# A change to a kernel

A Trainium2 kernel in raw Bass. Each change is traced through the code before it is run; then its result is given, and at the end why.

## The inputs

From the reference program:

~~~python
kernel_name = 'mk_conv_attn_hybrid_d2_conv_nchw384_r4_ec6125'
~~~

The reference program's inputs, by name, type and shape:

~~~text
x: float32 [16, 96, 16, 16]
L0_conv_weight_coord: float32 [1, 4, 2]
L0_conv_radius: float32 [1, 4, 1, 1]
L0_conv_weights: float32 [1, 96, 4]
L1_attn_w_attn: float32 [96, 288]
L1_attn_w_proj: float32 [96, 96]
L1_ffn_W1: float32 [384, 96]
L1_ffn_b1: float32 [384]
L1_ffn_W2: float32 [96, 384]
L1_ffn_b2: float32 [96]
~~~

## The kernel

This version passes the check below. Parts that the changes do not touch are left out, as marked.

~~~python
from contextlib import ExitStack
import numpy as np
import concourse.bass as bass
from concourse import mybir
F32 = mybir.dt.float32
BF16 = mybir.dt.bfloat16
ALU = mybir.AluOpType
ACT = mybir.ActivationFunctionType
AX = mybir.AxisListType
ds = bass.ds
P = 128
B, C, SIDE = 16, 96, 16
T = SIDE * SIDE
NT = T // P
HEADS = 6
HD = C // HEADS
KSIZE = 11
POINTS = 4
PAIRS = B // 2
HID = 4 * C
HC = HID // P
QGROUPS = 5
GB = B // QGROUPS
GT = GB * T
FIRST = 2 * T
SPANS = [slice(0, FIRST), slice(FIRST, GT)]
TILES = [range(0, FIRST // P), range(FIRST // P, GT // P)]
GN_GROUP = 3
W1_ROWS = HID // QGROUPS
W2_ROWS = C // QGROUPS
GN_EPS, LN_EPS, Q_EPS, QB = 1e-5, 1e-5, 1e-5, 128.0
NEG = -1e30
# ... lines 33 to 38 stand in the diff
def shape_constants():
# ... lines 40 to 58 left out
    return np.ascontiguousarray(np.concatenate([a.astype(np.float32) for a in parts], axis=1))
N_GRID = SIDE + NT * SIDE
# ... lines 61 to 67 stand in the diff
        def sb(name, shape, dt=F32):
# ... lines 69 to 75 stand in the diff
        toep = sb("toep", [P, POINTS, NT, SIDE, SIDE])
        cst = sb("cst", [P, N_CONST])
        wc_bc = sb("wc_bc", [P, POINTS * 2])
        rad_bc = sb("rad_bc", [P, POINTS])
        cw_bc = sb("cw_bc", [P, POINTS, C])
        grid_t = sb("grid_t", [P, POINTS, N_GRID])
        grid_n = sb("grid_n", [P, POINTS, N_GRID])
        nrinv = sb("nrinv", [P, 2, POINTS])
        ident = sb("ident", [P, P])
        ident16 = sb("ident16", [P, P], BF16)
        mask = sb("mask", [P, P])
        mask16 = sb("mask16", [P, P], BF16)
        ones = sb("ones", [P, P])
        ones16 = sb("ones16", [RING * HEADS, T], BF16)
        mhalf = sb("mhalf", [P, B * NT])
        gn_st = sb("gn_st", [C, B, 6])
        gn_mv = sb("gn_mv", [C, B, 2])
# ... lines 93 to 102 left out
        wa = sb("wa", [C, 3 * C])
        wp = sb("wp", [C, C])
        centre = sb("centre", [C, C])
# ... lines 106 to 109 left out
        rest_ring = sb("rest_ring", [C, 2, 2, T])
# ... lines 111 to 113 left out
        x_all = stack[0:C, :, :, :, :].rearrange("p r h s n -> p (r h s n)").bitcast(F32)[:, 0:B * T]
# ... lines 115 to 121 stand in the diff
        rsum = sb("rsum", [P, NT * HEADS])
        o_norm = sb("o_norm", [P, NT, C])
        ot_ring = sb("ot_ring", [C, 2, T])
        ln2_st = sb("ln2_st", [P, B * NT, 6])
        ln2_mean = sb("ln2_mean", [P, B * NT])
# ... lines 127 to 135 stand in the diff
        b2_s = sb("b2_s", [C, 1])
# ... lines 137 to 146 left out
        parts_v = parts[0:C, :].rearrange("c (b s k n) -> c (b s) k n", b=B, s=2, k=3)
# ... lines 148 to 150 left out
        x2t_ring = wide[0:C + 1, 2 * n_h:2 * n_h + 2 * GT].rearrange("p (s n) -> p s n", s=2)
        y2_ring = wide[0:C, 2 * n_h + 2 * GT:2 * n_h + 4 * GT].rearrange("p (s n) -> p s n", s=2)
        flat = xs_ring[:, :, :, :, :, :].rearrange("p s q t b c -> p (s q t b c)")
        out_ring = flat[0:C, 0:2 * GT].rearrange("p (s n) -> p s n", s=2)
# ... lines 155 to 172 stand in the diff
        s_gshift = sem("s_gshift")
        s_same = sem("s_same")
        s_ropet = sem("s_ropet")
        s_gsq = sem("s_gsq")
        s_gvar = sem("s_gvar")
        s_grid = sem("s_grid")
# ... lines 179 to 182 left out
        s_gst = sem("s_gst")
        s_gmv = sem("s_gmv")
# ... lines 185 to 192 stand in the diff
        s_wcen = sem("s_wcen")
        s_wsign = sem("s_wsign")
        s_wready = sem("s_wready")
# ... lines 196 to 198 left out
        s_cv = sem("s_cv")
        s_tok = sem("s_tok")
# ... lines 201 to 215 left out
        s_rest = sem("s_rest")
        s_p1 = sem("s_p1")
# ... lines 218 to 234 left out
        s_ontc = sem("s_ontc")
        s_proj = sem("s_proj")
        s_res = sem("s_res")
# ... lines 238 to 274 left out
        def gn_sums(k, moment):
# ... lines 276 to 281 stand in the diff
            if isinstance(count, int) and count <= 0:
                return
            eng.wait_ge(semaphore, count)
        def run(step, start, last):
            for n in range(start, last):
# ... lines 287 to 311 stand in the diff
                sp.wait_ge(s_p0, b + 1)
                sp.wait_ge(s_p1, b + 1)
                sp.wait_ge(s_p2, b + 1)
                wait(sp, s_sk, HEADS * (b - RING + 1))
                for r, (kp, qp) in enumerate(SLOTS):
                    q_part = parts[0:C, ds((b * 6 + qp) * T, T)]
                    src = bass.AP(q_part.tensor, q_part.offset, [q_part.ap[0], [(3 + kp - qp) * T, 2], [1, T]])
                    dst = stack[r * HD:(r + 1) * HD, slot, :, :, :].rearrange("d h s n -> d (h s n)")
                    sp.dma_start(dst, src).then_inc(s_stack[slot], 16)
# ... lines 321 to 392 left out
            def step_a(i, n0):
                if n0 >= 1:
                    ln_rstds(i, n0 - 1)
                if n0 == 1:
                    gn_rstds(2)
                if n0 >= 2:
                    sines(i, n0 - 2, 0)
                if n0 >= 3:
                    third(i, n0 - 3, 1)
                if n0 >= 2:
                    sines(i, n0 - 2, 1)
                    third(i, n0 - 2, 0)
# ... lines 405 to 471 left out
        @block.scalar
# ... lines 473 to 484 stand in the diff
                j, s = n0 + 2 * i, n0 % 2
                wait(act, s_xnt, j - 1)
                for u in range(2):
                    b = 2 * j + u
                    last = nc.scalar.activation(xn_ring[:, s, u, :],
                                                x_all[:, ds(b, 1), :].rearrange("c o n -> c (o n)"), ACT.Identity,
                                                bias=gn_shift[:, ds(b, 1)], scale=gn_rstd[:, ds(b, 1)])
                last.then_inc(s_xn, 1)
# ... lines 493 to 504 left out
            def first_parts(i, n0, u):
                b = 2 * (n0 + 2 * i) + u
# ... lines 507 to 512 stand in the diff
                wait(act, s_xlt, q - 1)
# ... lines 514 to 518 left out
            def ln_out(i, n0):
# ... lines 520 to 522 left out
                nc.scalar.copy(lt_ring[:, n0 % 2, :], bank[0:C, 4, :]).then_inc(s_lt, 1)
            def step_a(i, n0):
                j = n0 + 2 * i
                if n0 >= 2:
# ... lines 527 to 532 stand in the diff
                    act.wait_ge(s_gshift, 3)
                if n0 + 2 < PAIRS and n0 >= 1:
# ... lines 535 to 549 stand in the diff
                    qkv_out(i, n0 - 1, 0)
# ... lines 551 to 569 stand in the diff
                if b >= 2:
                    act.wait_ge(s_mrow[(b - 2) % RING], 16 * NT * ((b - 2) // RING + 1))
                nc.scalar.copy(nmax_t[:, b % 2, :], bank[0:NT * HEADS, 2 if b < 2 else 5, 3 * P:4 * P]).then_inc(s_mtc, 1)
            def exps(b, hp):
                for h in (2 * hp, 2 * hp + 1):
                    act.wait_ge(s_sk, HEADS * b + h + 1)
                    wait(act, s_pv, b - 1)
                    nc.scalar.activation(pt_ring[:, b % 2, h, :], bank[:, 3 + h % 2, 0:T + P], ACT.Exp,
                                         scale=float(HD) ** -0.5).then_inc(s_exp, 1)
# ... lines 579 to 585 stand in the diff
            def sums_out(b):
                act.wait_ge(s_pv, b + 1)
                wait(act, s_otr, b - 1)
# ... lines 589 to 606 stand in the diff
                if n in (2, 3):
                    first_parts(0, PAIRS - 1, n - 2)
            def channel_major(g, part):
                act.wait_ge(s_x2t, 2 * g + part + 1)
                wait(act, s_f1, 2 * HC * (g - 1))
                n = SPANS[part].stop - SPANS[part].start
                nc.scalar.copy(x2t_ring[0:C, g % 2, SPANS[part]], bank[0:C, x2_bank(g, part), 0:n]).then_inc(s_x2c, 1)
            def gelu(g, part):
# ... lines 615 to 618 left out
                for k, chunks in enumerate(pieces):
                    act.wait_ge(s_clip1, 2 - part if g == 0 else 2 * g + (1 if g < QGROUPS - 1 else HC) * part + k + 1)
# ... lines 621 to 628 left out
# ... lines 629 to 642 stand in the diff
            exps(0, 2)
# ... lines 644 to 666 left out
# ... lines 667 to 672 stand in the diff
            for k, cols in enumerate((slice(0, SIDE), slice(SIDE, N_GRID))):
                n = cols.stop - cols.start
                last = nc.vector.tensor_tensor(
# ... lines 676 to 696 stand in the diff
                nc.vector.tensor_scalar(gn_mean[:, cols], gn_sums(k, 0), 1.0 / GN_GROUP, None,
                                        ALU.mult).then_inc(s_gnsteps, 1)
                dve.wait_ge(s_gnsteps, 3 * k + 1)
                nc.vector.tensor_tensor(gn_tmp[:, 0, cols], gn_mv[:, cols, 0], gn_mean[:, cols],
                                        ALU.subtract).then_inc(s_gnsteps, 1)
                dve.wait_ge(s_gnsteps, 3 * k + 2)
                nc.vector.tensor_tensor(gn_tmp[:, 1, cols], gn_tmp[:, 0, cols], gn_tmp[:, 0, cols],
                                        ALU.mult).then_inc(s_gnsteps, 1)
                dve.wait_ge(s_gnsteps, 3 * k + 3)
                nc.vector.tensor_tensor(gn_tmp[:, 0, cols], gn_tmp[:, 1, cols], gn_mv[:, cols, 1],
                                        ALU.add).then_inc(s_gsq, 1)
            def gn_vars(k):
                cols = GN_COLS[k]
# ... lines 710 to 727 stand in the diff
                gy = grid_t[:, p, SIDE:N_GRID].unsqueeze(2).broadcast_to([P, NT * SIDE, SIDE])
                nc.vector.tensor_tensor(toep[:, p].rearrange("p t y x -> p (t y) x"), gx, gy,
                                        ALU.add).then_inc(s_cone, 1)
            def gn_shifts(k):
                cols = GN_COLS[k]
                dve.wait_ge(s_grstd, k + 1)
                nc.vector.scalar_tensor_tensor(gn_shift[:, cols], gn_mean[:, cols], -1.0, gn_rstd[:, cols],
                                               ALU.mult, ALU.mult).then_inc(s_gshift, 1)
            def weigh(i, n0):
                j, s = n0 + 2 * i, n0 % 2
                dve.wait_ge(s_xnt, j + 1)
                wait(dve, s_cv, j - 1)
                src = bank[:, s, 0:NT * 2 * C].rearrange("p (k c) -> p k c", c=C)
                for p in range(POINTS):
                    w = cw_bc[:, p, :].unsqueeze(1).broadcast_to([P, NT * 2, C])
# ... lines 743 to 759 stand in the diff
                wait(dve, s_rope, b - 1)
                nc.vector.tensor_tensor(rc_ring[:, u, :], qk_ring[:, u, :], cst[:, O_COS:O_COS + N_ROPE],
                                        ALU.mult).then_inc(s_rcos, 1)
            def second_parts(i, n0, u):
                b = 2 * (n0 + 2 * i) + u
                dve.wait_ge(s_p0, b + 1)
# ... lines 766 to 773 stand in the diff
                for t in range(4):
                    last = nc.vector.bn_stats(ln_st[:, s, t, :], tok[:, ds(2 * q + t // 2, 1), t % 2, :]
# ... lines 776 to 782 left out
                nc.vector.tensor_scalar(ln_var[:, s, :], ln_mv[:, s, :, 1], LN_EPS, None, ALU.add).then_inc(s_lnvar, 1)
            def rotate(i, n0, u):
# ... lines 785 to 788 left out
                nc.vector.tensor_tensor(qr_ring[:, u, :].rearrange("p (k d h) -> p k d h", h=HEADS, d=HD),
                                        rc_ring[:, u, :].rearrange("p (k h d) -> p k d h", h=HEADS, d=HD),
                                        rs_ring[:, u, :].rearrange("p (k h d) -> p k d h", h=HEADS, d=HD),
# ... lines 792 to 799 stand in the diff
                v1 = w1_b[0:C, 0:QGROUPS * W1_ROWS].rearrange("c (g r) -> c g r", g=QGROUPS)
                nc.vector.tensor_tensor(v1, v1, w_mean[0:C, 0, :].unsqueeze(2).broadcast_to([C, QGROUPS, W1_ROWS]),
                                        ALU.subtract).then_inc(s_wcen, 1)
            def centre_w2():
                for k in range(HC):
                    v2 = w2_b[:, k, 0:QGROUPS * W2_ROWS].rearrange("p (g r) -> p g r", g=QGROUPS)
                    last = nc.vector.tensor_tensor(
                        v2, v2, w_mean[:, 1, :].unsqueeze(2).broadcast_to([P, QGROUPS, W2_ROWS]), ALU.subtract)
# ... lines 808 to 813 stand in the diff
                if n0 >= 3:
# ... lines 815 to 860 stand in the diff
# ... lines 861 to 866 left out
            def second_stats(k):
                cols = LN2_COLS[k]
                even, odd = ln2_st[:, cols, 1], ln2_st[:, cols, 4]
                dve.wait_ge(s_l2st, cols.stop // NT)
# ... lines 871 to 900 left out
            def step_b(n):
# ... lines 902 to 907 left out
                if n == 0:
                    second_parts(0, PAIRS - 2, 1)
                if n in (1, 2):
# ... lines 911 to 923 stand in the diff
# ... lines 924 to 926 left out
# ... lines 927 to 932 stand in the diff
# ... lines 933 to 1090 left out
            scaled_output(g, 1)
# ... lines 1092 to 1098 stand in the diff
                nc.tensor.matmul(gn_sums(k, 0), same, gn_mv[:, cols, 0], start=True, stop=True).then_inc(s_gps, 1)
            def gn_var_sums(k):
                cols = GN_COLS[k]
# ... lines 1102 to 1110 stand in the diff
                wait(pe, s_xs, j - 1)
                for t in range(NT):
                    for u in range(2):
                        k = 2 * t + u
                        last = nc.tensor.transpose(bank[:, s, k * C:(k + 1) * C], xn_ring[:, s, u, t * P:(t + 1) * P],
                                                   ident[0:C, 0:C])
                last.then_inc(s_xnt, 1)
            def convolve(i, n0, t, k):
                s = n0 % 2
# ... lines 1120 to 1132 stand in the diff
                wait(pe, s_rest, b)
# ... lines 1134 to 1149 left out
            def transpose_ln(i, n0):
                pe.wait_ge(s_xl, n0 + 2 * i + 1)
                wait(pe, s_lt, n0 + 2 * i)
                for t in range(4):
# ... lines 1154 to 1196 stand in the diff
                    transpose_ln(i, n0 - 1)
                convolve(i, n0, 1, 1).then_inc(s_cv, 1)
                if n0 >= 2:
# ... lines 1200 to 1219 stand in the diff
                if g == 0:
                    pe.wait_ge(s_stack[slot], 16 * len(SLOTS) * (b // RING + 1))
                wait(pe, s_max, 2 * b + g)
                for h in range(3 * g, 3 * g + 3):
                    if h == 2 and b in (1, 2):
                        pe.wait_ge(s_mtc, b)
                    for t in range(NT):
# ... lines 1227 to 1230 left out
                        last = nc.tensor.matmul(bank[:, h % 3, first + t * P:first + size], ident16[:], mask16[:],
                                                start=False, stop=True)
                    last.then_inc(s_sq, 1)
# ... lines 1234 to 1250 stand in the diff
                                     stack[0:KROWS + 1, slot, h, 0, P:T], start=True, stop=True).then_inc(s_sk, 1)
            def transpose_max(b):
                pe.wait_ge(s_max, 2 * (b + 1))
                wait(pe, s_mtc, b)
                if b == 2:
                    pe.wait_ge(s_qk, B)
                    pe.wait_ge(s_vc, B)
                if b >= 4:
                    pe.wait_ge(s_on, b - 3)
                nc.tensor.transpose(bank[0:NT * HEADS, 2 if b < 2 else 5, 3 * P:4 * P], nmax[:, b % 2, :],
                                    ident[:]).then_inc(s_mt, 1)
# ... lines 1262 to 1311 left out
            def first_product(g, part, k):
# ... lines 1313 to 1317 left out
                if part == 0:
                    dst = bank[:, k, :]
                else:
                    dst = bank[:, (0, 2)[k // 2] if g == 0 else 3 + k // 2, (k % 2) * T:(k % 2 + 1) * T]
                nc.tensor.matmul(dst, w1_b[:, k * P:(k + 1) * P], x2t_ring[:, g % 2, SPANS[part]],
                                 start=True, stop=True).then_inc(s_f1, 1)
            def hidden_row(g):
                pe.wait_ge(s_gm1, g + 1)
                dst = bank[0:1, 4, T:T + P] if g else bank[0:1, 5, 3 * P:4 * P]
                nc.tensor.transpose(dst, gmax1[:, 0:1], ident[:]).then_inc(s_row1, 1)
            def hidden_all(g):
                pe.wait_ge(s_top1, g + 1)
                dst = bank[:, 4, T:T + 1] if g else bank[:, 5, 3 * P:3 * P + 1]
                nc.tensor.matmul(dst, ones[0:1, :], top1[:], start=True, stop=True).then_inc(s_all1, 1)
            def step_b(n):
# ... lines 1333 to 1352 stand in the diff
                    pe.wait_ge(s_on, B - 2)
                    pe.wait_ge(s_mtc, B)
                    hidden_row(0)
# ... lines 1356 to 1365 stand in the diff
                    hidden_all(0)
# ... lines 1367 to 1370 left out
                if n == 14:
# ... lines 1372 to 1374 left out
                    first_product(0, 0, 0)
# ... lines 1376 to 1382 stand in the diff
            project_qkv(0, n - 2, 1)
            pe.wait_ge(s_id16, 1)
            pe.wait_ge(s_kones, 16)
            pe.wait_ge(s_tok, n)
# ... lines 1387 to 1406 left out
            pe.wait_ge(s_tok, PAIRS)
            pe.wait_ge(s_lt, PAIRS)
# ... lines 1409 to 1411 left out
            scores_k(0, 1)
# ... lines 1413 to 1420 stand in the diff
                if k == 0:
# ... lines 1422 to 1426 left out
                else:
                    pe.wait_ge(s_h, 2 * g + (1, 2, 3, 4, 4, 5)[HC * part + k])
# ... lines 1429 to 1513 left out
            for t in range(NT):
                last = nc.tensor.transpose(bank[0:C, 4, t * P:(t + 1) * P], tok[:, B - 1, t, :], ident[:])
# ... lines 1516 to 1522 stand in the diff
    import concourse.bacc as _bacc
    from concourse import mybir as _mybir
    from concourse.bass_utils import run_bass_kernel_spmd as _run
# ... lines 1526 to 1532 stand in the diff
# ... lines 1533 to 1538 left out
~~~

## The check

Each version is built for the chip and then run in the instruction-level simulator with its race detector on. The run must end, and the outputs must be finite and agree with the reference within bounds. A version can fail by a data race, a semaphore race, a deadlock, NaN or inf, wrong values, a read of memory that it has not written, or a refusal by the build. The simulator fills memory that was never written with NaN and refuses most reads of bytes that still belong to an earlier tile. The race detector takes semaphore waits and drains, with what follows from them, as order. Queue order serves between TensorE's matmuls and transposes, except in the row-tile case below; on another engine it does not order a compute instruction's write after an earlier compute instruction's read, whatever the distance. It also counts as data races, when nothing orders them, two engines on one PSUM bank and 32-partition quadrant, reads included; two matmuls from different row tiles of one tiling mode into one bank and quadrant; and two Pool instructions in which different Q7 cores both read or both write the same 16 partitions, the cores being counted from each operand's start partition. A wait on an engine's compute instruction covers its earlier compute instructions. Most reads of SBUF or PSUM bytes last written under another tensor's name are refused, padding included.

## Change 1, to the kernel above

~~~diff
--- before.py
+++ after.py
@@ -33,6 +33,7 @@
 SLOTS = [(0, 0), (0, 1), (0, 2), (1, 0), (1, 1), (2, 0)]
 KROWS = len(SLOTS) * HD
 GN_COLS = [slice(0, 4), slice(4, 8), slice(8, B)]
+X_LOADS = [slice(0, 2), slice(2, 4), slice(4, 8), slice(8, 12), slice(12, B)]
 LN2_COLS = [slice(g * GB * NT, min(g + 2, QGROUPS) * GB * NT) for g in range(0, QGROUPS, 2)]
 RING = 6
 FIRST_ORDER = [(5, 4, 6), (4, 5, 6, 2, 3), (1, 2, 3, 5, 6)]
@@ -61,7 +62,7 @@
 N_ROPE = NT * 2 * C
 O_COS, O_SIN, O_SAME = N_GRID, N_GRID + N_ROPE, N_GRID + 2 * N_ROPE
 N_CONST = O_SAME + C
-def build(nc, x, weight_coord, radius, conv_w, w_attn, w_proj, w1, b1, w2, b2, const, out):
+def build(nc, x, x_tok, weight_coord, radius, conv_w, w_attn, w_proj, w1, b1, w2, b2, const, out):
     x_v = x.rearrange("b c h w -> c b (h w)")
     out_v = out.rearrange("b c h w -> c b (h w)")
     with ExitStack() as ctx:
@@ -69,7 +70,6 @@
             return ctx.enter_context(nc.sbuf_tensor(name, shape, dt))
         def sem(name):
             return ctx.enter_context(nc.semaphore(name))
-        x_ring = sb("x_ring", [C, 2, 2, T])
         xn_ring = sb("xn_ring", [C, 2, 2, T])
         tok = sb("tok", [P, B, NT, C])
         xs_ring = sb("xs_ring", [P, 2, POINTS, NT, 2, C])
@@ -115,7 +115,6 @@
         x_all = x_all.rearrange("c (b n) -> c b n", b=B)
         v_ring = sb("v_ring", [P, 2, NT, HEADS, 2 * HD])
         pt_ring = sb("pt_ring", [P, 2, HEADS, T + P])
-        cw_in = pt_ring[:, 0, 0, 0:C * POINTS].rearrange("p (c k) -> p c k", k=POINTS)
         nmax = sb("nmax", [P, 2, NT * HEADS])
         nmax_t = sb("nmax_t", [NT * HEADS, 2, P], BF16)
         o_ring = sb("o_ring", [C, 2, 2 * T])
@@ -127,9 +126,7 @@
         ln2_tmp = sb("ln2_tmp", [P, 3, B * NT])
         ln2_var = sb("ln2_var", [P, B * NT])
         ln2_rstd = sb("ln2_rstd", [P, B * NT])
-        w1_in = sb("w1_in", [P, HC, C])
         w1_b = sb("w1_b", [C + 1, HID])
-        w2_in = sb("w2_in", [C, HID])
         w2_b = sb("w2_b", [P, HC, C])
         w_sum = sb("w_sum", [P, 2, QGROUPS])
         w_mean = sb("w_mean", [P, 2, QGROUPS])
@@ -155,18 +152,19 @@
         last_out = flat[0:C, 2 * (GT + GB * NT * C):2 * (GT + GB * NT * C) + T]
         x2_ring = flat[:, 2 * GT:2 * GT + 2 * GB * NT * C].rearrange("p (s t c) -> p s t c", s=2, c=C)
         bank = ctx.enter_context(nc.psum_tensor("bank", [P, 8, 512], F32))
-        s_xall = [sem(f"s_xall{i}") for i in range(4)]
+        s_xall = [sem(f"s_xall{i}") for i in range(len(X_LOADS))]
         s_small = sem("s_small")
         s_weights = sem("s_weights")
-        s_xr = [sem(f"s_xr{i}") for i in range(2)]
+        s_xtok = [sem(f"s_xtok{i}") for i in range(4)]
+        s_wa = sem("s_wa")
         s_zero = sem("s_zero")
         s_ident = sem("s_ident")
         s_setup = sem("s_setup")
         s_id16 = sem("s_id16")
         s_vones = sem("s_vones")
+        s_xones = sem("s_xones")
         s_rinv = sem("s_rinv")
         s_cw = sem("s_cw")
-        s_cwt = sem("s_cwt")
         s_centre = sem("s_centre")
         s_wac = sem("s_wac")
         s_wacopy = sem("s_wacopy")
@@ -185,8 +183,6 @@
         s_gps = sem("s_gps")
         s_gnsteps = sem("s_gnsteps")
         s_grstd = sem("s_grstd")
-        s_wtr = sem("s_wtr")
-        s_wcopy = sem("s_wcopy")
         s_wsum = sem("s_wsum")
         s_wps = sem("s_wps")
         s_wmean = sem("s_wmean")
@@ -276,6 +272,8 @@
             first = GN_COLS[k].start + B * moment
             n = GN_COLS[k].stop - GN_COLS[k].start
             return bank[0:C, 4, first:first + n] if k < 2 else bank[0:C, 6, 3 * P + first:3 * P + first + n]
+        def load_x_all(eng, k):
+            eng.dma_start(x_all[:, X_LOADS[k], :], x_v[:, X_LOADS[k], :]).then_inc(s_xall[k], 16)
         def x2_bank(g, part):
             return {(0, 0): 0, (0, 1): 1, (1, 0): 2, (1, 1): 1}.get((g, part), 7)
         def wait(eng, semaphore, count):
@@ -287,25 +285,22 @@
                 step(0, n)
         @block.sync
         def _(sp):
-            sp.dma_start(x_all[:, 0:4, :], x_v[:, 0:4, :]).then_inc(s_xall[0], 16)
+            load_x_all(sp, 0)
+            load_x_all(sp, 1)
             sp.dma_start(cst[:, 0:N_GRID], const[:, 0:N_GRID]).then_inc(s_small, 16)
             sp.dma_start(cst[:, O_SAME:N_CONST], const[:, O_SAME:N_CONST]).then_inc(s_same, 16)
-            for k in range(2):
-                sp.dma_start(x_ring[:, k, :, :], x_v[:, 2 * k:2 * k + 2, :]).then_inc(s_xr[k], 16)
-            sp.dma_start(x_all[:, 8:12, :], x_v[:, 8:12, :]).then_inc(s_xall[2], 16)
+            sp.dma_start(wa[:], w_attn).then_inc(s_wa, 16)
+            def load_tokens(k):
+                sp.dma_start(tok[:, 4 * k:4 * k + 4, :, :], x_tok[:, 4 * k:4 * k + 4, :, :]).then_inc(s_xtok[k], 16)
+            load_x_all(sp, 3)
+            load_tokens(0)
             sp.wait_ge(s_ones16, 1)
             sp.dma_start(stack[KROWS:KROWS + 1, :, :, 1, :].rearrange("o r h n -> o (r h) n"), ones16[:]
                          ).then_inc(s_kones, 16)
             sp.dma_start(cst[:, O_COS:O_SAME], const[:, O_COS:O_SAME]).then_inc(s_ropet, 16)
-            sp.dma_start(wa[:], w_attn).then_inc(s_weights, 16)
+            for k in range(1, 4):
+                load_tokens(k)
             sp.dma_start(wp[:], w_proj).then_inc(s_weights, 16)
-            def load_x(i, n0):
-                wait(sp, s_cv, n0 - 1 + 2 * i)
-                b = 2 * n0 + 4 * i
-                sp.dma_start(x_ring[:, n0 % 2, :, :], x_v[:, ds(b, 2), :]).then_inc(s_xr[n0 % 2], 16)
-            with sp.Fori(0, PAIRS // 2 - 1) as i:
-                for u in range(2):
-                    load_x(i, 2 + u)
             sp.wait_ge(s_xn, PAIRS)
             def stack_image(b):
                 slot = b % RING
@@ -473,12 +468,11 @@
         def _(act):
             act.dma_start(wc_bc[:], weight_coord.rearrange("o p k -> o (p k)").broadcast_to([P, POINTS * 2])).then_inc(s_small, 16)
             act.dma_start(rad_bc[:], radius.rearrange("o p a b -> o (p a b)").broadcast_to([P, POINTS])).then_inc(s_small, 16)
-            act.dma_start(cw_in.rearrange("p c k -> p (c k)"),
-                          conv_w.rearrange("o c k -> o (c k)").broadcast_to([P, C * POINTS])).then_inc(s_cw, 16)
-            act.dma_start(x_all[:, 4:8, :], x_v[:, 4:8, :]).then_inc(s_xall[1], 16)
-            act.dma_start(x_all[:, 12:16, :], x_v[:, 12:16, :]).then_inc(s_xall[3], 16)
-            act.dma_start(w1_in[:], w1.rearrange("(c p) k -> p c k", p=P)).then_inc(s_weights, 16)
-            act.dma_start(w2_in[:], w2).then_inc(s_weights, 16)
+            act.dma_start(cw_bc[:].rearrange("p k c -> p (k c)"), conv_w.broadcast_to([P, POINTS * C])).then_inc(s_cw, 16)
+            load_x_all(act, 2)
+            load_x_all(act, 4)
+            act.dma_start(w1_b[0:C, :], w1).then_inc(s_weights, 16)
+            act.dma_start(w2_b[:], w2).then_inc(s_weights, 16)
             act.dma_start(w1_b[C:C + 1, :], b1.rearrange("(o c) -> o c", o=1)).then_inc(s_weights, 16)
             act.dma_start(b2_s[:], b2.rearrange("(c o) -> c o", o=1), allow_slow_non_contiguous=True).then_inc(s_weights, 16)
             def normalise(i, n0):
@@ -507,6 +501,10 @@
                 wait(act, s_qkt, b + 1)
                 nc.scalar.copy(parts_v[:, ds(2 * b, 2), 0, :],
                                bank[0:C, 7, :].rearrange("c (s n) -> c s n", s=2)).then_inc(s_p0, 1)
+            def second_cast(i, n0, u):
+                b = 2 * (n0 + 2 * i) + u
+                wait(act, s_rest, b + 1)
+                nc.scalar.copy(parts_v[:, ds(2 * b, 2), 1, :], rest_ring[:, u]).then_inc(s_p1, 1)
             def ln_apply(i, n0):
                 q, s = n0 + 2 * i, n0 % 2
                 wait(act, s_lnrstd, q + 1)
@@ -527,6 +525,8 @@
                     qkv_out(i, n0 - 2, 1)
                 if n0 >= 1:
                     ln_apply(i, n0 - 1)
+                if n0 >= 3:
+                    second_cast(i, n0 - 3, 1)
                 if n0 >= 2:
                     first_parts(i, n0 - 2, 0)
                 if n0 == 2:
@@ -535,15 +535,8 @@
                     normalise(i, n0 + 2)
                 if n0 >= 1:
                     ln_out(i, n0 - 1)
-                if n0 == 5:
-                    act.wait_ge(s_wcen, 2)
-                    w1_v, w2_v = w1_b[0:C, 0:QGROUPS * W1_ROWS], w2_b[:, :, 0:QGROUPS * W2_ROWS]
-                    nc.scalar.activation(w1_v, w1_v, ACT.Sign)
-                    nc.scalar.activation(w2_v, w2_v, ACT.Sign).then_inc(s_wsign, 1)
-                act.wait_ge(s_cv, j + 1)
-                nc.scalar.copy(tok[:, ds(2 * j, 2), :, :],
-                               bank[:, 2 + n0 % 2, 0:NT * 2 * C].rearrange("p (t b c) -> p b t c", t=NT, b=2)
-                               ).then_inc(s_tok, 1)
+                if n0 >= 2:
+                    second_cast(i, n0 - 2, 0)
                 if n0 >= 2:
                     first_parts(i, n0 - 2, 1)
                 if n0 >= 1:
@@ -551,19 +544,14 @@
             cone_relu(0)
             act.wait_ge(s_gshift, 1)
             normalise(0, 0)
-            normalise(0, 1)
             cone_relu(1)
             cone_relu(2)
             cone_relu(3)
+            normalise(0, 1)
+            act.wait_ge(s_wac, 1)
+            nc.scalar.copy(wa[:], bank[0:C, 6, 0:3 * C]).then_inc(s_wacopy, 1)
             act.wait_ge(s_gshift, 2)
             normalise(0, 2)
-            step_a(0, 0)
-            act.wait_ge(s_wac, 1)
-            nc.scalar.copy(wa[:], bank[0:C, 6, 0:3 * C]).then_inc(s_wacopy, 1)
-            act.wait_ge(s_wtr, 1)
-            nc.scalar.copy(w1_b[0:C, :], bank[0:C, 5, 0:HID]).then_inc(s_wcopy, 1)
-            act.wait_ge(s_wtr, 2)
-            nc.scalar.copy(w2_b[:].rearrange("p k c -> p (k c)"), bank[:, 7, 0:HC * C]).then_inc(s_wcopy, 1)
             run(step_a, 1, PAIRS)
             def max_out(b):
                 act.wait_ge(s_mt, b + 1)
@@ -579,7 +567,8 @@
             def norm_out(b):
                 act.wait_ge(s_ont, b + 1)
                 wait(act, s_proj, b - 1)
-                nc.scalar.copy(ot_ring[:, b % 2, :], bank[0:C, 6, 0:T]).then_inc(s_ontc, 1)
+                src = bank[0:C, 3:5, 3 * P:4 * P] if b < B - 2 else bank[0:C, 6, 0:T].rearrange("c (t n) -> c t n", t=NT)
+                nc.scalar.copy(ot_ring[:, b % 2, :].rearrange("c (t n) -> c t n", t=NT), src).then_inc(s_ontc, 1)
             def values(b):
                 nc.scalar.copy(v_ring[:, b % 2, :, :, 0:HD].rearrange("p t h d -> p (t h) d"),
                                v_all[:, b, :, :].rearrange("p t (h d) -> p (t h) d", d=HD)).then_inc(s_v, 1)
@@ -589,18 +578,25 @@
                 nc.scalar.copy(o_ring[:, b % 2, :], bank[0:C, 7, :]).then_inc(s_o, 1)
             def step_b(n):
                 exps(n, 0)
-                exps(n, 1)
                 if n + 2 < B:
                     max_out(n + 2)
+                exps(n, 1)
+                if n >= 2:
+                    norm_out(n - 2)
+                if n in (3, 4):
+                    second_cast(0, PAIRS - 1, n - 3)
                 values(n)
+                if n == 9:
+                    act.wait_ge(s_wcen, 2)
+                    w1_v, w2_v = w1_b[0:C, 0:QGROUPS * W1_ROWS], w2_b[:, :, 0:QGROUPS * W2_ROWS]
+                    nc.scalar.activation(w1_v, w1_v, ACT.Sign)
+                    nc.scalar.activation(w2_v, w2_v, ACT.Sign).then_inc(s_wsign, 1)
                 if n == 13:
                     channel_major(0, 0)
                     channel_major(0, 1)
                 if n == 14:
                     channel_major(1, 1)
                 sums_out(n - 1)
-                if n >= 2:
-                    norm_out(n - 2)
                 exps(n, 2)
                 if n == 13:
                     channel_major(1, 0)
@@ -629,14 +625,17 @@
             qkv_out(0, PAIRS - 2, 1)
             max_out(0)
             ln_apply(0, PAIRS - 1)
+            second_cast(0, PAIRS - 3, 1)
             ln_out(0, PAIRS - 1)
             first_parts(0, PAIRS - 2, 0)
             qkv_out(0, PAIRS - 1, 0)
             max_out(1)
             first_parts(0, PAIRS - 2, 1)
+            second_cast(0, PAIRS - 2, 0)
             act.wait_ge(s_vones, 1)
             exps(0, 0)
             qkv_out(0, PAIRS - 1, 1)
+            second_cast(0, PAIRS - 2, 1)
             exps(0, 1)
             max_out(2)
             values(0)
@@ -667,6 +666,26 @@
             nc.scalar.copy(last_out, bank[0:C, 4, 0:T]).then_inc(s_last, 1)
         @block.vector
         def _(dve):
+            nc.vector.memset(x2t_ring[C:C + 1, :, :], 1.0).then_inc(s_xones, 1)
+            dve.wait_ge(s_ident, 1)
+            nc.vector.tensor_scalar(centre[:], ident[0:C, 0:C], -1.0 / C, None, ALU.add).then_inc(s_centre, 1)
+            dve.wait_ge(s_setup, 1)
+            nc.vector.tensor_copy(mask16[:], mask[:])
+            nc.vector.tensor_copy(ident16[:], ident[:]).then_inc(s_id16, 1)
+            def gn_stats(batches):
+                for b in batches:
+                    for k in range(len(X_LOADS)):
+                        if b == X_LOADS[k].start:
+                            dve.wait_ge(s_xall[k], 16)
+                    nc.vector.bn_stats(gn_st[:, b, :], x_all[:, b, :]).then_inc(s_gst, 1)
+            def gn_channels(k):
+                cols = GN_COLS[k]
+                for b in range(cols.start, cols.stop):
+                    dve.wait_ge(s_gst, b + 1)
+                    last = nc.vector.bn_aggr(gn_mv[:, b, :], gn_st[:, b, :])
+                last.then_inc(s_gmv, 1)
+            gn_stats(range(0, 4))
+            gn_channels(0)
             dve.wait_ge(s_small, 16 * 3)
             nc.vector.reciprocal(nrinv[:, 0, :], rad_bc[:]).then_inc(s_rinv, 1)
             at = wc_bc[:].rearrange("p (q k) -> p q k", k=2)
@@ -676,21 +695,6 @@
                     grid_t[:, :, cols], cst[:, cols].unsqueeze(1).broadcast_to([P, POINTS, n]),
                     at[:, :, k].unsqueeze(2).broadcast_to([P, POINTS, n]), ALU.subtract)
             last.then_inc(s_grid, 1)
-            dve.wait_ge(s_rinv, 1)
-            nc.vector.tensor_scalar(nrinv[:, 1, :], nrinv[:, 0, :], -1.0, None, ALU.mult).then_inc(s_rinv, 1)
-            dve.wait_ge(s_grid, 1)
-            nc.vector.tensor_scalar(grid_n[:], grid_t[:], -1.0, None, ALU.mult).then_inc(s_grid, 1)
-            def gn_stats(batches):
-                for b in batches:
-                    if b % 4 == 0:
-                        dve.wait_ge(s_xall[b // 4], 16)
-                    nc.vector.bn_stats(gn_st[:, b, :], x_all[:, b, :]).then_inc(s_gst, 1)
-            def gn_channels(k):
-                cols = GN_COLS[k]
-                for b in range(cols.start, cols.stop):
-                    dve.wait_ge(s_gst, b + 1)
-                    last = nc.vector.bn_aggr(gn_mv[:, b, :], gn_st[:, b, :])
-                last.then_inc(s_gmv, 1)
             def gn_means(k):
                 cols = GN_COLS[k]
                 dve.wait_ge(s_gps, 2 * k + 1)
@@ -710,18 +714,21 @@
                 dve.wait_ge(s_gps, 2 * k + 2)
                 nc.vector.tensor_scalar(gn_tmp[:, 2, cols], gn_sums(k, 1), 1.0 / GN_GROUP,
                                         GN_EPS, ALU.mult, ALU.add).then_inc(s_gvar, 1)
+            gn_means(0)
+            dve.wait_ge(s_rinv, 1)
+            nc.vector.tensor_scalar(nrinv[:, 1, :], nrinv[:, 0, :], -1.0, None, ALU.mult).then_inc(s_rinv, 1)
+            dve.wait_ge(s_grid, 1)
+            nc.vector.tensor_scalar(grid_n[:], grid_t[:], -1.0, None, ALU.mult).then_inc(s_grid, 1)
+            gn_vars(0)
             dve.wait_ge(s_grid, 2)
             nc.vector.tensor_tensor(grid_t[:], grid_t[:], grid_n[:], ALU.max).then_inc(s_grid, 1)
             dve.wait_ge(s_rinv, 2)
             dve.wait_ge(s_grid, 3)
             nc.vector.tensor_tensor(grid_t[:], grid_t[:], nrinv[:, 1, :].unsqueeze(2).broadcast_to(
                 [P, POINTS, N_GRID]), ALU.mult).then_inc(s_grid, 1)
-            gn_stats(range(0, 4))
-            gn_channels(0)
             dve.wait_ge(s_grid, 4)
             nc.vector.tensor_scalar(grid_t[:, :, SIDE:N_GRID], grid_t[:, :, SIDE:N_GRID], 1.0, None,
                                     ALU.add).then_inc(s_grid, 1)
-            gn_means(0)
             dve.wait_ge(s_grid, 5)
             def cone(p):
                 gx = grid_t[:, p, 0:SIDE].unsqueeze(1).broadcast_to([P, NT * SIDE, SIDE])
@@ -743,17 +750,19 @@
                     last = nc.vector.tensor_tensor(xs_ring[:, s, p].rearrange("p t b c -> p (t b) c"), src, w, ALU.mult)
                 last.then_inc(s_xs, 1)
             cone(0)
-            gn_vars(0)
+            gn_shifts(0)
             cone(1)
-            dve.wait_ge(s_cw, 16)
-            nc.vector.tensor_copy(cw_bc[:], cw_in.rearrange("p c k -> p k c")).then_inc(s_cwt, 1)
-            gn_shifts(0)
             cone(2)
             cone(3)
-            dve.wait_ge(s_cwt, 1)
+            dve.wait_ge(s_cw, 16)
             weigh(0, 0)
             gn_stats(range(4, 8))
             gn_channels(1)
+            gn_means(1)
+            weigh(0, 1)
+            gn_vars(1)
+            gn_stats(range(8, 12))
+            gn_shifts(1)
             def cosines(i, n0, u):
                 b = 2 * (n0 + 2 * i) + u
                 dve.wait_ge(s_qk, b + 1)
@@ -766,8 +775,14 @@
                 wait(dve, s_p2, b - 1)
                 nc.vector.tensor_tensor(rest_ring[:, u], bank[0:C, 7, :].rearrange("c (s n) -> c s n", s=2),
                                         parts_v[:, ds(2 * b, 2), 0, :], ALU.subtract).then_inc(s_rest, 1)
-                dve.wait_ge(s_rest, b + 1)
-                nc.vector.tensor_copy(parts_v[:, ds(2 * b, 2), 1, :], rest_ring[:, u]).then_inc(s_p1, 1)
+            def add_conv(i, n0):
+                q = n0 + 2 * i
+                if q % 2 == 0:
+                    dve.wait_ge(s_xtok[q // 2], 16)
+                dve.wait_ge(s_cv, q + 1)
+                t_q = tok[:, ds(2 * q, 2), :, :]
+                nc.vector.tensor_tensor(t_q, bank[:, 2 + n0 % 2, 0:NT * 2 * C].rearrange("p (t b c) -> p b t c", t=NT, b=2),
+                                        t_q, ALU.add).then_inc(s_tok, 1)
             def ln_stats(i, n0):
                 q, s = n0 + 2 * i, n0 % 2
                 wait(dve, s_tok, q + 1)
@@ -792,8 +807,8 @@
                                         ALU.add).then_inc(s_rope, 1)
             def weight_means():
                 dve.wait_ge(s_wps, 1)
-                nc.vector.tensor_scalar(w_mean[0:C, 0, :], bank[0:C, 7, 0:QGROUPS], 1.0 / (W1_ROWS * C), None, ALU.mult)
-                nc.vector.tensor_scalar(w_mean[:, 1, :], bank[:, 7, QGROUPS:2 * QGROUPS], 1.0 / (W2_ROWS * HID), None,
+                nc.vector.tensor_scalar(w_mean[0:C, 0, :], bank[0:C, 6, 0:QGROUPS], 1.0 / (W1_ROWS * C), None, ALU.mult)
+                nc.vector.tensor_scalar(w_mean[:, 1, :], bank[:, 6, QGROUPS:2 * QGROUPS], 1.0 / (W2_ROWS * HID), None,
                                         ALU.mult).then_inc(s_wmean, 1)
             def centre_w1():
                 dve.wait_ge(s_wmean, 1)
@@ -808,6 +823,7 @@
                 last.then_inc(s_wcen, 1)
             def step_a(i, n0):
                 if n0 >= 1:
+                    add_conv(i, n0 - 1)
                     ln_stats(i, n0 - 1)
                 if n0 >= 2:
                     cosines(i, n0 - 2, 0)
@@ -815,46 +831,28 @@
                     second_parts(i, n0 - 3, 1)
                 if n0 >= 2:
                     rotate(i, n0 - 2, 0)
-                if n0 == 2:
-                    weight_means()
                 if n0 + 1 < PAIRS:
                     weigh(i, n0 + 1)
                 if n0 >= 2:
                     cosines(i, n0 - 2, 1)
                     second_parts(i, n0 - 2, 0)
                     rotate(i, n0 - 2, 1)
-                if n0 == 3:
-                    centre_w1()
-                if n0 == 4:
-                    centre_w2()
-                if n0 == 5:
-                    nc.vector.memset(w1_b[0:C, QGROUPS * W1_ROWS:HID], 0.0)
-                    nc.vector.memset(x2t_ring[C:C + 1, :, :], 1.0)
-                    nc.vector.memset(w2_b[:, :, QGROUPS * W2_ROWS:C], 0.0).then_inc(s_wready, 1)
-            weigh(0, 1)
-            gn_means(1)
-            dve.wait_ge(s_ident, 1)
-            nc.vector.tensor_scalar(centre[:], ident[0:C, 0:C], -1.0 / C, None, ALU.add).then_inc(s_centre, 1)
-            gn_vars(1)
-            gn_stats(range(8, 12))
-            gn_shifts(1)
+            dve.wait_ge(s_ropet, 16)
+            step_a(0, 1)
             gn_stats(range(12, B))
             gn_channels(2)
-            dve.wait_ge(s_setup, 1)
-            nc.vector.tensor_copy(mask16[:], mask[:])
-            nc.vector.tensor_copy(ident16[:], ident[:]).then_inc(s_id16, 1)
-            dve.wait_ge(s_ropet, 16)
-            step_a(0, 1)
             gn_means(2)
             gn_vars(2)
-            dve.wait_ge(s_wcopy, 1)
-            nc.vector.tensor_reduce(w_sum[0:C, 0, :], w1_b[0:C, 0:QGROUPS * W1_ROWS].rearrange(
-                "c (g r) -> c g r", g=QGROUPS), op=ALU.add, axis=AX.X).then_inc(s_wsum, 1)
-            dve.wait_ge(s_wcopy, 2)
-            nc.vector.tensor_reduce(w_sum[:, 1, :], w2_b[:, :, 0:QGROUPS * W2_ROWS].rearrange(
-                "p k (g r) -> p g k r", g=QGROUPS), op=ALU.add, axis=AX.XY).then_inc(s_wsum, 1)
             gn_shifts(2)
             run(step_a, 2, PAIRS - 1)
+            def weight_sums(k):
+                if k == 0:
+                    dve.wait_ge(s_weights, 16 * 5)
+                    nc.vector.tensor_reduce(w_sum[0:C, 0, :], w1_b[0:C, 0:QGROUPS * W1_ROWS].rearrange(
+                        "c (g r) -> c g r", g=QGROUPS), op=ALU.add, axis=AX.X).then_inc(s_wsum, 1)
+                else:
+                    nc.vector.tensor_reduce(w_sum[:, 1, :], w2_b[:, :, 0:QGROUPS * W2_ROWS].rearrange(
+                        "p k (g r) -> p g k r", g=QGROUPS), op=ALU.add, axis=AX.XY).then_inc(s_wsum, 1)
             def maxima(b, g):
                 dve.wait_ge(s_sq, HEADS * b + 3 * (g + 1))
                 if g == 0:
@@ -911,13 +909,25 @@
                     cosines(0, PAIRS - 1, n - 1)
                 if n >= 3:
                     add_attention(n - 3)
+                if n == 6:
+                    weight_means()
                 if n + 3 < B:
                     maxima(n + 3, 1)
                 if n in (1, 2):
                     rotate(0, PAIRS - 1, n - 1)
+                if n in (4, 5):
+                    weight_sums(n - 4)
+                if n == 6:
+                    centre_w1()
+                if n == 7:
+                    centre_w2()
+                if n == 8:
+                    nc.vector.memset(w1_b[0:C, QGROUPS * W1_ROWS:HID], 0.0)
+                    nc.vector.memset(w2_b[:, :, QGROUPS * W2_ROWS:C], 0.0).then_inc(s_wready, 1)
                 if n == 9:
                     second_stats(0)
             n = PAIRS - 1
+            add_conv(0, n - 1)
             ln_stats(0, n - 1)
             cosines(0, n - 2, 0)
             second_parts(0, n - 3, 1)
@@ -927,6 +937,7 @@
             second_parts(0, n - 2, 0)
             rotate(0, n - 2, 1)
             maxima(0, 1)
+            add_conv(0, n)
             ln_stats(0, n)
             cosines(0, n - 1, 0)
             second_parts(0, n - 2, 1)
@@ -1092,7 +1103,6 @@
         @block.tensor
         def _(pe):
             same = cst[0:C, O_SAME:O_SAME + C]
-            pe.wait_ge(s_same, 16)
             def gn_mean_sums(k):
                 cols = GN_COLS[k]
                 pe.wait_ge(s_gmv, k + 1)
@@ -1102,9 +1112,16 @@
                 pe.wait_ge(s_gsq, k + 1)
                 nc.tensor.matmul(gn_sums(k, 1), same, gn_tmp[:, 0, cols],
                                  start=True, stop=True).then_inc(s_gps, 1)
+            def warm_up(count):
+                for k in range(count):
+                    nc.tensor.matmul(bank[:, 7, 0:P], ident[:], ident[:], start=True, stop=True)
+            pe.wait_ge(s_ident, 1)
+            warm_up(9)
+            pe.wait_ge(s_same, 16)
             gn_mean_sums(0)
+            warm_up(1)
             gn_var_sums(0)
-            pe.wait_ge(s_ident, 1)
+            warm_up(4)
             def transpose_pair(i, n0):
                 j, s = n0 + 2 * i, n0 % 2
                 pe.wait_ge(s_xn, j + 1)
@@ -1120,13 +1137,9 @@
                 dst = bank[:, 2 + s, t * 2 * C:(t + 1) * 2 * C]
                 for p in range(POINTS):
                     w = toep[:, p, k].rearrange("p y x -> p (y x)")[:, t * P:(t + 1) * P]
-                    nc.tensor.matmul(dst, w, xs_ring[:, s, p, k].rearrange("p b c -> p (b c)"),
-                                     start=(k == 0 and p == 0), stop=False)
-                if k == NT - 1:
-                    for u in range(2):
-                        last = nc.tensor.matmul(dst[:, u * C:(u + 1) * C], x_ring[:, s, u, t * P:(t + 1) * P],
-                                                ident[0:C, 0:C], start=False, stop=(u == 1))
-                    return last
+                    last = nc.tensor.matmul(dst, w, xs_ring[:, s, p, k].rearrange("p b c -> p (b c)"),
+                                            start=(k == 0 and p == 0), stop=(k == NT - 1 and p == POINTS - 1))
+                return last
             def transpose_qk(i, n0, u):
                 b = 2 * (n0 + 2 * i) + u
                 pe.wait_ge(s_rope, b + 1)
@@ -1154,43 +1167,31 @@
                     last = nc.tensor.transpose(bank[0:C, 4, t * P:(t + 1) * P], xl_ring[:, n0 % 2, t, :], ident[:])
                 last.then_inc(s_xlt, 1)
             def weight_sums():
-                pe.wait_ge(s_setup, 1)
                 pe.wait_ge(s_wsum, 2)
-                nc.tensor.matmul(bank[0:C, 7, 0:QGROUPS], ones[0:C, 0:C], w_sum[0:C, 0, :], start=True, stop=True)
-                nc.tensor.matmul(bank[:, 7, QGROUPS:2 * QGROUPS], ones[:], w_sum[:, 1, :], start=True,
+                nc.tensor.matmul(bank[0:C, 6, 0:QGROUPS], ones[0:C, 0:C], w_sum[0:C, 0, :], start=True, stop=True)
+                nc.tensor.matmul(bank[:, 6, QGROUPS:2 * QGROUPS], ones[:], w_sum[:, 1, :], start=True,
                                  stop=True).then_inc(s_wps, 1)
-            def prepare_weights():
-                pe.wait_ge(s_weights, 16 * 6)
-                pe.wait_ge(s_centre, 1)
-                nc.tensor.matmul(bank[0:C, 6, 0:3 * C], centre[:], wa[:], start=True, stop=True).then_inc(s_wac, 1)
-                for k in range(HC):
-                    last = nc.tensor.transpose(bank[0:C, 5, k * P:(k + 1) * P], w1_in[:, k, :], ident[:])
-                last.then_inc(s_wtr, 1)
-                for k in range(HC):
-                    last = nc.tensor.transpose(bank[:, 7, k * C:(k + 1) * C], w2_in[:, k * P:(k + 1) * P],
-                                               ident[0:C, 0:C])
-                last.then_inc(s_wtr, 1)
             transpose_pair(0, 0)
+            pe.wait_ge(s_wa, 16)
+            pe.wait_ge(s_centre, 1)
+            nc.tensor.matmul(bank[0:C, 6, 0:3 * C], centre[:], wa[:], start=True, stop=True).then_inc(s_wac, 1)
             pe.wait_ge(s_toep, POINTS)
             def step_a(i, n0):
                 j = n0 + 2 * i
-                pe.wait_ge(s_xr[n0 % 2], 16 * (n0 // 2 + i + 1))
                 pe.wait_ge(s_xs, j + 1)
                 wait(pe, s_tok, j - 1)
                 convolve(i, n0, 0, 0)
-                if n0 + 1 < PAIRS:
+                if n0 >= 2:
                     transpose_pair(i, n0 + 1)
                 if n0 >= 2:
                     project_qkv(i, n0 - 2, 1)
                 convolve(i, n0, 0, 1)
-                if n0 == 2:
-                    weight_sums()
+                if n0 == 1:
+                    transpose_pair(i, n0 + 1)
                 convolve(i, n0, 1, 0)
                 if n0 == 1:
                     pe.wait_ge(s_wacopy, 1)
                     gn_mean_sums(2)
-                if n0 == 2:
-                    pe.wait_ge(s_wmean, 1)
                 if n0 >= 2:
                     transpose_qk(i, n0 - 2, 0)
                 if n0 >= 1:
@@ -1200,20 +1201,17 @@
                     transpose_qk(i, n0 - 2, 1)
                 if n0 == 1:
                     gn_var_sums(2)
-                    pe.wait_ge(s_wcopy, 2)
                     pe.wait_ge(s_gvar, 3)
                 if n0 >= 1:
                     project_qkv(i, n0 - 1, 0)
-            pe.wait_ge(s_xr[0], 16)
             pe.wait_ge(s_xs, 1)
             convolve(0, 0, 0, 0)
             transpose_pair(0, 1)
             convolve(0, 0, 0, 1)
             gn_mean_sums(1)
             convolve(0, 0, 1, 0)
+            gn_var_sums(1)
             convolve(0, 0, 1, 1).then_inc(s_cv, 1)
-            gn_var_sums(1)
-            prepare_weights()
             run(step_a, 1, PAIRS - 1)
             def scores_q(b, g):
                 slot = b % RING
@@ -1234,17 +1232,23 @@
             def transpose_norm(b, t):
                 if t == 0:
                     pe.wait_ge(s_on, b + 1)
-                    wait(pe, s_res, b)
-                last = nc.tensor.transpose(bank[0:C, 6, t * P:(t + 1) * P], o_norm[:, t, :], ident[:])
+                    if b >= B - 2:
+                        pe.wait_ge(s_res, b)
+                dst = bank[0:C, 3 + t, 3 * P:4 * P] if b < B - 2 else bank[0:C, 6, t * P:(t + 1) * P]
+                last = nc.tensor.transpose(dst, o_norm[:, t, :], ident[:])
                 if t == NT - 1:
                     last.then_inc(s_ont, 1)
             def scores_k(b, hp):
                 slot = b % RING
                 if hp == 0:
                     pe.wait_ge(s_mrow[slot], 16 * NT * (b // RING + 1))
+                if hp == 2 and b >= 2:
+                    pe.wait_ge(s_ontc, b - 1)
                 for e in range(2):
                     h = 2 * hp + e
                     wait(pe, s_exp, HEADS * b + h - 1)
+                    if hp == 1 and b >= 2:
+                        transpose_norm(b - 2, e)
                     nc.tensor.matmul(bank[:, 3 + e, P:P + T], stack[0:KROWS + 1, slot, h, 1, 0:P],
                                      stack[0:KROWS + 1, slot, h, 0, :], start=True, stop=True)
                     nc.tensor.matmul(bank[:, 3 + e, 0:P], stack[0:KROWS + 1, slot, h, 1, P:T],
@@ -1333,20 +1337,26 @@
                 scores_k(n, 0)
                 if n + 3 < B:
                     scores_q(n + 3, 0)
+                if n + 2 < B:
+                    transpose_max(n + 2)
                 if n == 13:
                     pe.wait_ge(s_max, 2 * B)
                     transpose_x2(0, 0)
                     transpose_x2(0, 1)
                     transpose_x2(1, 0)
                 if n == 14:
+                    pe.wait_ge(s_wsign, 1)
+                    pe.wait_ge(s_wready, 1)
+                    pe.wait_ge(s_xones, 1)
                     first_product(0, 1, 0)
                     first_product(0, 1, 1)
                     pe.wait_ge(s_x2c, 3)
                     first_product(0, 1, 2)
                 scores_k(n, 1)
-                if n + 2 < B:
-                    transpose_max(n + 2)
                 weighted_values(n - 1)
+                if n == 6:
+                    pe.wait_ge(s_res, n - 2)
+                    weight_sums()
                 if n + 3 < B:
                     scores_q(n + 3, 1)
                 if n == 15:
@@ -1356,10 +1366,9 @@
                 if n in (2, 3):
                     pe.wait_ge(s_o, n)
                     transpose_qk(0, PAIRS - 1, n - 2)
-                if n >= 2:
-                    for t in range(NT):
-                        transpose_norm(n - 2, t)
                 scores_k(n, 2)
+                if n == 6:
+                    pe.wait_ge(s_wmean, 1)
                 if n >= 2:
                     project_out(n - 2)
                 if n == 15:
@@ -1376,7 +1385,6 @@
                     pe.wait_ge(s_raw1, 2)
                     first_product(0, 0, 2)
             n = PAIRS - 1
-            pe.wait_ge(s_xr[n % 2], 16 * (n // 2 + 1))
             pe.wait_ge(s_xs, n + 1)
             pe.wait_ge(s_tok, n - 1)
             convolve(0, n, 0, 0)
@@ -1413,8 +1421,6 @@
             scores_q(3, 1)
             transpose_max(2)
             scores_k(0, 2)
-            pe.wait_ge(s_wsign, 1)
-            pe.wait_ge(s_wready, 1)
             for n in range(1, B):
                 step_b(n)
             def second_product(g, part, k):
@@ -1516,7 +1522,13 @@
             last.then_inc(s_t2last, 1)
             output_row(g)
             output_all(g)
-_INS = ["x", "L0_conv_weight_coord", "L0_conv_radius", "L0_conv_weights", "L1_attn_w_attn", "L1_attn_w_proj",
+LAYOUTS = {
+    "x_tok": lambda i: i["x"].reshape(B, C, NT, P).transpose(3, 0, 2, 1),
+    "L0_conv_weights": lambda i: i["L0_conv_weights"].transpose(0, 2, 1).reshape(1, POINTS * C),
+    "L1_ffn_W1": lambda i: i["L1_ffn_W1"].transpose(1, 0),
+    "L1_ffn_W2": lambda i: i["L1_ffn_W2"].reshape(C, HC, P).transpose(2, 1, 0),
+}
+_INS = ["x", "x_tok", "L0_conv_weight_coord", "L0_conv_radius", "L0_conv_weights", "L1_attn_w_attn", "L1_attn_w_proj",
         "L1_ffn_W1", "L1_ffn_b1", "L1_ffn_W2", "L1_ffn_b2"]
 def kernel(**inputs):
     import numpy as _np
@@ -1526,7 +1538,7 @@
     nc = _bacc.Bacc("TRN2", target_bir_lowering=False, num_devices=1)
     arrays, args = {}, []
     for name in _INS:
-        a = _np.ascontiguousarray(inputs[name])
+        a = _np.ascontiguousarray(LAYOUTS[name](inputs) if name in LAYOUTS else inputs[name])
         arrays[f"in_{name}"] = a
         args.append(nc.dram_tensor(f"in_{name}", a.shape, _mybir.dt.from_np(a.dtype), kind="ExternalInput").ap())
     table = shape_constants()
~~~

### Trace

**1. The diff, hunk by hunk.**
- `X_LOADS` splits x_all into five loads on `s_xall[0..4]`.
- `x_tok` is a new DRAM input. `x_ring`, `cw_in`, `w1_in`, `w2_in` and their semaphores go.
- `s_xtok`, `s_wa` and `s_xones` are new.
- SP loads `wa` on `s_wa`, tok in four parts, and `wp` last on `s_weights`.
- ACT loads `cw_bc`, `w1_b[0:C]` and `w2_b` directly.
- ACT gains `second_cast` (formerly DVE) and loses the tok copy. Its Sign calls move to n = 9, and `norm_out` reads banks 3 and 4.
- DVE gains `add_conv`. The GroupNorm order shifts, and weight sums, means and centring move to steps 4–7.
- PE gains `warm_up` on bank 7 and loses the x_ring matmuls and `prepare_weights`. `weight_sums` moves to bank 6 at n = 6, `transpose_norm` goes inside `scores_k`, and `transpose_max` comes earlier.
- The host transposes four arrays.

**2. GroupNorm start.** Do the split loads still cover each `bn_stats`? For b = 0, 2, 4, 8, 12, `gn_stats` meets `b == X_LOADS[k].start` and waits on `s_xall[k]`. Loads 0, 1 and 3 are on SP, 2 and 4 on ACT, so all five exist. `warm_up` writes only bank 7, which has no reader this early, and reads `ident` after `pe.wait_ge(s_ident, 1)`.

Bank 4 alternates. `gn_var_sums(0)` waits for `s_gsq` 1, after DVE's read of the mean sums. `gn_mean_sums(1)` waits for `s_gmv` 2, and `gn_vars(0)` precedes that increment on DVE. No PE write meets a DVE read there.

**3. First trips of phase A: is there a cycle?** PE order is transpose_pair(0), the wa matmul, convolve 0, transpose_pair(1), `gn_mean_sums(1)`, `gn_var_sums(1)`, then `s_cv` 1. DVE order is weigh 0, `gn_channels(1)`, `gn_means(1)`, weigh 1, `gn_vars(1)`, `gn_shifts(1)`, then `add_conv(0, 0)`, which waits `s_cv` 1.
- `gn_var_sums(1)` needs `s_gsq` 2, incremented before weigh 1.
- weigh 1 needs `s_xnt` 2, which comes from transpose_pair(1), earlier on PE.
- In step 1, DVE's weigh(2) needs `s_xnt` 3. PE issues transpose_pair(2) before `gn_mean_sums(2)`, which needs DVE's later `gn_channels(2)`.

The printed edges are acyclic. Pool's placement of `gn_rstds(0)` and `gn_rstds(1)` is left out.

**4. tok and add_conv.** Pair q reads tok batches 2q and 2q+1, and `if q % 2 == 0: dve.wait_ge(s_xtok[q // 2], 16)` covers four batches. Pairs 0, 4 and 6 wait on loads 0, 2 and 3. PE rewrites bank 2+s only after `wait(pe, s_tok, j - 1)`, so DVE's read is over. Only one operand comes from PSUM, which is legal.

**5. second_cast on ACT.** The b order is 2(n0−3)+1 then 2(n0−2), so `s_p1` counts upward. It waits `s_rest` b+1. Is `rest_ring[:, u]` overwritten under the ACT read? DVE writes it after `wait(dve, s_p2, b - 1)`. Pool's `third` produces `s_p2`, and its own waits are left out. In the prologue, cast(PAIRS−2, 1) needs DVE's step_b(0), while ACT has already issued exps(0, 0). No printed cycle follows.

**6. transpose_norm in banks 3 and 4.** Take b = 2, hp = 1.
- For e = 0, h = 2, PE waits `s_exp` 13, so head 0's exp has left bank 3. Then the transpose writes columns 384:512.
- For e = 1, `s_exp` 14 frees bank 4.
- ACT's `norm_out(0)` follows exps(2, 1), which waited `s_sk` 16, so both score matmuls are complete.
- The next bank 3 write is at hp = 2, after `pe.wait_ge(s_ontc, b - 1)` = 1.

At n = 15 the transposed image is 13, still below B − 2. Images 14 and 15 use bank 6 on both sides.

**7. Earlier transpose_max.** At n = 4 it writes image 6 to bank 5 after `s_on` ≥ 3, so normalisation of image 2 has finished. ACT's `max_out(6)` is issued before exps(4, 1), matching PE, which issues `transpose_max(6)` before `scores_k(4, 1)`. The orders agree.

**8. Weight path in bank 6.** At n = 6 PE waits `s_res` 4, so DVE's add of image 3 is done. The sums need `s_wsum` 2, made in DVE steps 4 and 5. DVE's `weight_means` follows `add_attention(3)`. PE waits `s_wmean` before `project_out(4)`. `s_wcen` reaches 2 at DVE step 7, and ACT signs at step 9. At n = 14 PE waits `s_wsign`, `s_wready` and `s_xones` before the first `first_product`. The memset of row C moves from n0 = 5 to the start. The definition of `wide` is left out, so this move cannot be fully tested.

**9. Waits lost with `prepare_weights`.** The removed block held `pe.wait_ge(s_weights, 16 * 6)`, covering six DMAs: wa, wp, w1, w2, b1 and b2. It also held the `s_centre` wait and the `s_wtr` increments. What replaces each on the reading engine?
- wa: `pe.wait_ge(s_wa, 16)` before the centring matmul.
- w1, w2 and b1: DVE waits `dve.wait_ge(s_weights, 16 * 5)` in `weight_sums(0)`, and PE learns of it through `s_wsum` at n = 6 and `s_wready` at n = 14.
- wp: the DMA is `sp.dma_start(wp[:], w_proj).then_inc(s_weights, 16)`, and the only printed wait that covers it is that same DVE wait at DVE step 4.

The count is 5 × 16 = 80: wp, w1, w2, b1, b2. The number itself is right.

**10. When is wp first read?** PE's `step_b(n)` has `if n >= 2: project_out(n - 2)`, so the first output projection, image 0, is at n = 2. Its body is left out, but `wp` is the projection weight and this is the projection. `weight_sums` on PE, with `pe.wait_ge(s_wsum, 2)`, comes only at n = 6. `project_out(0)` through `project_out(3)` therefore precede it.

Could an earlier PE wait carry the order indirectly? PE at n = 2 waits on `s_on`, `s_max`, `s_exp`, `s_mrow` and the like. DVE reaches its `s_weights` wait only at n = 4, after `add_attention(1)`. Its step 2 or 3 increments cannot carry an order acquired at step 4.

Does the SP queue help, since stack and row DMAs issue after wp? The Trainium skill's DMA page says completion is not FIFO per issuing engine, and a DMA's landing is known only from its own full semaphore count. Stack semaphores do not stand for wp.

Could a hidden wait inside `project_out` exist? Before, PE had already waited for all six. An unchanged hidden wait for 96 would now never be met, since the total is 80. A smaller one could be satisfied by other loads. No printed line orders the read.

**11. Consequence.** In time, wp lands long before n = 2, so values would be right and no NaN would appear. The race detector judges order by waits, not by time, and the DMA write of `wp` and PE's read have none.

**12. Weighing.** Phase A, the bank 3 and 4 transposes and the weight path close on printed lines. What remains is `wp`: its only cover went with `wait_ge(s_weights, 16 * 6)`, and the replacement sits on DVE, two steps after PE's first use. This holds on every schedule. The forecast is a data race between the `wp` load and `project_out(0)`. The residual doubt is the left-out body of `project_out`.

Verdict before the run: it fails with a data race (chance of passing: 10 in 100).

### Result

The version passed the check. It also gave the right result on a Trainium2 chip.

## Why change 1 passed

A near version failed with a data race:

~~~text
PsumBankConflict: PSUM bank conflict (core 0): PE WRITE(bank) and the earlier DVE READ(bank) both use PSUM bank 6, partitions 0-31, and nothing orders them: the earlier instruction is DVE instruction #286 and engine PE is only synchronized with DVE instructions through #285.
Prior Instruction I-1837 : DVE TensorTensor wait:S[s_proj]>=4 out=[dt.float32@tok_set+576:[[3072, 128], [1, 192]]] in=[dt.float32@bank_set+3328:[[4096, 128], [1, 192]], dt.float32@tok_set+576:[[3072, 128], [1, 192]]] op=AluOpType.add  update:S[s_res]++1
[cut]
~~~

From that version to this one:

~~~diff
--- before.py
+++ after.py
@@ -910,4 +910,6 @@
                 if n >= 3:
                     add_attention(n - 3)
+                if n == 6:
+                    weight_means()
                 if n + 3 < B:
                     maxima(n + 3, 1)
@@ -917,5 +919,4 @@
                     weight_sums(n - 4)
                 if n == 6:
-                    weight_means()
                     centre_w1()
                 if n == 7:
@@ -1354,4 +1355,7 @@
                 scores_k(n, 1)
                 weighted_values(n - 1)
+                if n == 6:
+                    pe.wait_ge(s_res, n - 2)
+                    weight_sums()
                 if n + 3 < B:
                     scores_q(n + 3, 1)
@@ -1360,10 +1364,10 @@
                     pe.wait_ge(s_mtc, B)
                     hidden_row(0)
-                if n == 6:
-                    weight_sums()
                 if n in (2, 3):
                     pe.wait_ge(s_o, n)
                     transpose_qk(0, PAIRS - 1, n - 2)
                 scores_k(n, 2)
+                if n == 6:
+                    pe.wait_ge(s_wmean, 1)
                 if n >= 2:
                     project_out(n - 2)
~~~

The delicate place is bank 6 at n = 6. DVE's `add_attention(3)` reads the projection there, and PE's `weight_sums()` then writes columns 0 to 9 of that bank. Different columns give no protection, because the check counts conflicts per bank and 32-partition quadrant. The Trainium skill's PSUM page measures the same hazard on trn2.

The near version called `weight_sums()` after `scores_q(n + 3, 1)` with no wait on that add. Its message names the pair's DVE side: a TensorTensor waiting `S[s_proj]>=4`, reading `bank_set+3328` (bank 6, column 256) and incrementing `s_res`. That is the fourth add, image 3. PE was synchronized only through DVE #285, one short of #286. The PE instruction's id is not shown; it is likely the first matmul of `weight_sums()`.

This version puts `pe.wait_ge(s_res, n - 2)`, so 4, directly before `weight_sums()`, which covers #286. Afterwards `pe.wait_ge(s_wmean, 1)` keeps `project_out(4)` from writing bank 6 while DVE reads the means.

The `wp` load is likely ordered for the checker by SP's later stack loads, on which PE waits in `scores_q`. The message does not test this.

The trace in hindsight. Steps 9 to 12 went wrong. Step 9 called DVE's `dve.wait_ge(s_weights, 16 * 5)` "the only printed wait that covers it". Step 10 then dismissed the SP queue using the DMA page's rule that completion is not FIFO.

That is the page's general rule, but the forecast was for the checker, whose text takes semaphore waits, with what follows from them, as order, though its rule on an engine's earlier instructions names compute instructions only. SP issues `wp` before any `stack_image` DMA, and PE's `scores_q` has `pe.wait_ge(s_stack[slot], 16 * len(SLOTS) * (b // RING + 1))` well before `project_out(0)`. The likely reading is that this wait covers `wp`; the trace assumed the opposite without setting it against the check. No message confirms it, and the body of `project_out` is not printed.

Step 10 also took the page too far. The page's warning is about a later DMA on fewer engines; it says that each engine's increment lands only after that engine's earlier writes. By its rule for the engine count, `wp` (96 partitions) and each stack load (96 partitions read, 16 written) use all 16 engines, so the full stack count likely covers `wp` on the chip too. The correct chip run shows that `wp` arrived in time there, not that anything orders it. "Holds on every schedule" was unfounded. Step 8 had closed the real bank 6 risk correctly.

To carry over. When a weight load loses its own wait, trace which later DMAs of the same issuing queue the reader waits on, and judge the checker's order and the chip's completion rule separately. When a PSUM bank gets a new writer, find the semaphore of its last reader, whatever the columns.
